# A change to a kernel

A Trainium2 kernel in raw Bass. Each change is traced through the code before it is run; then its result is given, and at the end why.

## The inputs

From the reference program:

~~~python
kernel_name = 'mk_gnn_ffn_d2_gnn_r8_c04f3a'
~~~

The reference program's inputs, by name, type and shape:

~~~text
x: float32 [1250, 768]
src: int32 [20000]
dst: int32 [20000]
L0_gnn_W0: float32 [768, 768]
L0_gnn_al0: float32 [12, 64]
L0_gnn_ar0: float32 [12, 64]
L0_gnn_b0: float32 [768]
L0_gnn_W1: float32 [768, 768]
L0_gnn_al1: float32 [12, 64]
L0_gnn_ar1: float32 [12, 64]
L0_gnn_b1: float32 [768]
L0_gnn_W2: float32 [768, 768]
L0_gnn_al2: float32 [1, 768]
L0_gnn_ar2: float32 [1, 768]
L0_gnn_b2: float32 [768]
L0_ffn_router_w: float32 [8, 768]
L0_ffn_w1: float32 [8, 256, 768]
L0_ffn_w2: float32 [8, 768, 256]
L1_gnn_W1: float32 [768, 2048]
L1_gnn_a1_src: float32 [4, 512]
L1_gnn_a1_dst: float32 [4, 512]
L1_gnn_b1: float32 [2048]
L1_gnn_W2: float32 [2048, 768]
L1_gnn_a2_src: float32 [1, 768]
L1_gnn_a2_dst: float32 [1, 768]
L1_gnn_b2: float32 [768]
L1_ffn_Wg: float32 [768, 8]
L1_ffn_W1: float32 [8, 768, 384]
L1_ffn_b1: float32 [8, 384]
L1_ffn_W2: float32 [8, 384, 768]
L1_ffn_b2: float32 [8, 768]
~~~

## The kernel

This version passes the check below. Parts that the changes do not touch are left out, as marked.

~~~python
from contextlib import ExitStack
import numpy as np
import concourse.bass as bass
from concourse import mybir
F32 = mybir.dt.float32
BF16 = mybir.dt.bfloat16
I16 = mybir.dt.int16
I32 = mybir.dt.int32
ALU = mybir.AluOpType
ACT = mybir.ActivationFunctionType
AX = mybir.AxisListType
N = 1250
P = 125
T = N // P
HALF = N // 2
HT = T // 2
# ... lines 17 to 22 left out
EX = 8
# ... lines 24 to 26 left out
RING = 4
YG = 6
ROWS = 120
OUTPUTS = ([(0, t) for t in range(YG)] + [(1, 0), (1, 1), (1, 2), (0, 6), (1, 3), (0, 7), (1, 4), (0, 8), (1, 5), (0, 9)]
           + [(1, t) for t in range(6, T)])
SLOPE = 0.2
ST = 128
# ... lines 34 to 39 stand in the diff
LAST_ADD_AT = [1, 3, 5, 7, 9]
LAST_HEADS = 10
LAST_MORE = 2 * (len(LAST_ADD_AT) - len(ADD_AT))
ADDS, TURNS = 2 * len(ADD_AT), 2 * (T - len(ADD_AT))
FIRST_LEAN = [0, 1, 2, 3, 4, 5, 7, 9]
MORE = len(FIRST_LEAN) - len(ADD_AT)
FIRST_BLOCK = 6
# ... lines 47 to 49 left out
TURN_BANK, BACK_BANK = 7, 6
# ... lines 51 to 60 left out
def heads_before(h, each, first):
    return 0 if isinstance(h, int) and h == 0 else each * (h - 1) + first
def split(total, parts):
    out, at = [], 0
# ... lines 65 to 70 left out
class Step:
# ... lines 72 to 78 left out
    def enter(self, i, per_round):
        self.kept = self.base + self.k
        self.base, self.k, self.per = self.kept + i * per_round, 0, per_round
    def leave(self, rounds):
        assert self.k == self.per, (self.k, self.per)
        self.base, self.k = self.kept + rounds * self.per, 0
class Gat:
    def __init__(self, name, heads, width, k_tiles, prep, spill, add_z, signals, before):
        self.inner = before if before is not None and before.batched else None
# ... lines 88 to 104 left out
        banks = 2 * heads if self.batched else T * heads
        own = not self.batched
        laid = heads - own
        of_rest = [n - (u == 0) for u, n in enumerate(of)]
# ... lines 109 to 120 left out
        self.since = {k: [0, 0] if isinstance(v, list) else 0 for k, v in self.totals.items()}
        if before is not None:
            for k in self.totals:
                had, more = before.since[k], before.totals[k]
                self.since[k] = [x + y for x, y in zip(had, more)] if isinstance(had, list) else had + more
# ... lines 126 to 170 left out
class Moe:
    def __init__(self, name, inner, balanced, bias, sem, yg_in, yg_free, before):
        self.name, self.I, self.IC, self.balanced, self.bias = name, inner, inner // 128, balanced, bias
# ... lines 174 to 182 left out
        self.exp_in = s("exp_in")
        self.exped = s("exped")
        self.probs = s("probs")
        self.imp_ready = s("imp_ready")
        self.picked = s("picked")
        self.counts = s("counts")
        self.placed = s("placed")
        self.gates = s("gates")
        self.xn_out = s("xn_out", 2)
        self.list_ready = s("list_ready")
        self.listed = s("listed")
# ... lines 194 to 205 left out
        self.yg_in, self.yg_free, self.before = yg_in, yg_free, before
        self.y_done = s("y_done")
        self.stored = s("stored")
def graph_transformer(nc, A, out):
    ctx = ExitStack()
    with ctx:
# ... lines 212 to 216 left out
        def sb(name, shape, dt=F32):
            return ctx.enter_context(nc.sbuf_tensor(name, shape, dt))
        AT = sb("edge_counts", [P, T, N], I16)
# ... lines 220 to 230 left out
        def carve(at, parts, width):
            assert at + width <= ARENA, (at, width)
            return arena[0:parts, at:at + width]
        P_AT, P_W = 0, 12500
        Z_AT, Z_W = P_AT + P_W, 10260
# ... lines 236 to 240 left out
        KEPT_AT = Z_AT + T * 513
        MADE_AT = KEPT_AT + 304
        YG_AT = MADE_AT + 2 * 2048
# ... lines 244 to 246 left out
        banks = [psum[:, i * 512:(i + 1) * 512] for i in range(8)]
        def dram(name, shape, dt=F32):
# ... lines 249 to 316 left out
        for n, L in enumerate(layers):
# ... lines 318 to 327 left out
            if L.spill:
                L.xin = [carve(XN_AT + u * L.K, P, L.K) for u in range(2)]
                at = YG_AT + YG * C
# ... lines 331 to 333 left out
            if L.prep == "elu":
                L.low = [carve(at + u * L.K, P, L.K) for u in range(2)]
                at += 2 * L.K
                L.xbias = carve(Z_AT + T * 12 * 65 if L.inner is not None else at, P, L.K)
# ... lines 338 to 344 left out
            vectors_at = MADE_AT if L.spill else S_AT - 2 * L.F
            L.al_b = [carve(vectors_at + u * L.F, P, L.F).rearrange("p (h d) -> p h d", h=L.H) for u in range(2)]
            at = S_AT
            if L.H > 1:
                L.elb = [carve(at + u * N, P, N) for u in range(2)]
                at += 2 * N
            if L.batched:
                L.erb = [carve(at + u * N, P, N) for u in range(2)]
                at += 2 * N
# ... lines 354 to 356 left out
                L.elt = carve(at, 24, N)
                at += 4 * HALF
                L.rb2 = [carve(at + u * N, P, N) for u in range(2)]
                at += 2 * N
                L.row = [carve(Z_AT + T * 12 * 65, P, N), L.rb2[0]]
                L.sums = carve(Z_AT + T * 12 * 65, 65, HALF)
                L.last_sums = [carve(P_AT + CK * C + half * HALF, 65, HALF) for half in range(2)]
            else:
                L.rb = [carve(at + u * 2 * N, P, 2 * N).rearrange("p (r d) -> p r d", r=2) for u in range(min(2, L.H))]
                at += 2 * N * min(2, L.H)
                L.row = [L.rb[0][:, r, :] for r in range(2)]
# ... lines 368 to 380 left out
            else:
                assert at <= ACC_AT
            if L.spill:
                L.elt = carve(at, 24, N)
            if L.batched:
                L.z = carve(Z_AT, P, T * L.H * 65).rearrange("p (t h f) -> p t h f", t=T, h=L.H)
                L.z_ones = L.z[:, :, :, 64:65]
            elif L.spill:
                L.zh = [carve(Z_AT + u * T * 513, P, T * 513).rearrange("p (t f) -> p t f", t=T) for u in range(2)]
                held = (L.H - 1) * L.D
                L.stage = [carve(ACC_AT + u * held, P, held).rearrange("p (h f) -> p h f", h=L.H - 1) for u in range(2)]
            else:
                L.z = carve(Z_AT, P, T * (C + 1)).rearrange("p (t f) -> p t f", t=T)
# ... lines 394 to 397 left out
        for n, M in enumerate(moes):
# ... lines 399 to 408 left out
            if n == 0:
                at = weights_at(Z_AT, 1)
                M.xg = carve(at, ST, C)
                M.xgt = carve(at + C, 128, CK * ST).rearrange("p (k n) -> p k n", k=CK)
                M.ht = carve(at + 2 * C, 128, M.IC * ST).rearrange("p (k n) -> p k n", k=M.IC)
                assert at + 2 * C + M.IC * ST <= KEPT_AT
                M.y = carve(XN_AT, ST, C)
                xt_late = P_AT + 2 * layers[3].F
                at = weights_at(P_AT + 9 * layers[3].F // 2, 0)
            else:
                at = weights_at(P_AT, 1)
                xt_late = at
                M.xg = carve(at, ST, C)
                M.xgt = carve(at + C, 128, CK * ST).rearrange("p (k n) -> p k n", k=CK)
                M.y = carve(at + 2 * C, ST, C)
                M.ht = carve(at + 3 * C, 128, M.IC * ST).rearrange("p (k n) -> p k n", k=M.IC)
                at = weights_at(at + 3 * C + M.IC * ST, 0)
                M.b2s = [carve(Z_AT + 2 * T * ST + u * C, ST, C) for u in range(2)]
                assert Z_AT + 2 * T * ST + 2 * C <= KEPT_AT
            assert at <= Z_AT and xt_late + 2 * CK * P <= P_AT + T * HALF
# ... lines 429 to 434 left out
            M.lower = carve(Z_END + 3 * C, P, P)
            M.lanes = carve(Z_END + 3 * C + P, P, ST)
            assert Z_END + 3 * C + P + ST <= S_AT
            at = XN_AT + 2 * C
            M.wr = carve(at, 128, CK * EX).rearrange("p (k e) -> p k e", k=CK)
            at += CK * EX
            M.steps = carve(at, P, LIST)
            at += LIST
# ... lines 443 to 450 stand in the diff
            M.gate = [carve(at + (2 + k) * T, P, T) for k in range(2)]
            at += 4 * T
            M.span = carve(at, 1, 2 * EX).bitcast(I32)
            at += 2 * EX
            M.list = carve(at, ST, LIST).bitcast(I32)
            M.rows = carve(at + LIST, ST, 1).bitcast(I32)
            at += LIST + 1
            M.onesq = carve(at, P, P)
            assert at + P <= MADE_AT
            at = MADE_AT
            g = [carve(at + j * T * EX, P, T * EX) for j in range(8)]
            at += 8 * T * EX
            M.g = [a.rearrange("p (t e) -> p t e", t=T) for a in g]
# ... lines 464 to 477 stand in the diff
        at = G0 + HALF
        e_nat = [carve(at + j * PER * EP, GROUPS, PER * EP).bitcast(I32) for j in range(2)]
        at += 2 * PER * EP
        e_f = [carve(at + j * PER * EP, GROUPS, PER * EP) for j in range(2)]
        at += 2 * PER * EP
        e_t = carve(at, EP, 2 * PER * GROUPS).rearrange("p (w a j) -> p w a j", w=2, a=PER)
# ... lines 484 to 489 left out
        row = carve(at + 46, 1, 2 * T)
# ... lines 491 to 495 left out
        oh_s = [carve(at + u * HALF, EP, N // 2).bitcast(BF16) for u in range(PER)]
# ... lines 497 to 501 left out
        a_blk = [carve(at + u * N, P, N) for u in range(2)]
        cuts = split(N, 3)
        CUT = (HALF + 1) // 2
        gs = {n: sem("graph_" + n) for n in (
            "in", "float", "et_ready", "et_sb", "ranges", "ranges_t", "zero",
# ... lines 507 to 519 left out
        def graph_sync(e):
# ... lines 521 to 524 left out
            for j, name in enumerate(("dst", "src")):
# ... lines 526 to 529 left out
        def load_vectors(e, L):
            if L.late:
                e.wait_ge(L.v_in, L.since["v_in"] + 16)
            for u, r in enumerate((L.al, L.ar)):
# ... lines 534 to 536 left out
        def load_residual(e, L, M):
# ... lines 538 to 540 left out
            e.dma_start(M.lanes, over(A["lanes"])).then_inc(M.c_in, 16)
            e.dma_start(M.order, over(A["order"])).then_inc(M.c_in, 16)
            e.dma_start(M.steps, over(A["steps"])).then_inc(M.c_in, 16)
            e.dma_start(M.node, A["node_ids"]).then_inc(M.c_in, 16)
            e.dma_start(M.lower, A["before"]).then_inc(M.c_in, 16)
# ... lines 546 to 552 left out
        def load_first_tiles(e, L, tiles):
            for t in tiles:
# ... lines 555 to 557 left out
        def gat_sync(e, L):
# ... lines 559 to 578 left out
            def lay_r2(h, u, i, first, more):
# ... lines 580 to 587 left out
                if not first:
                    e.dma_start(L.rb2[u], over(r_rows[h, T:2 * T, :].rearrange("t p -> (t p)"))).then_inc(L.rb2_in[u], 16)
                for half in range(2):
                    if not first:
# ... lines 592 to 641 left out
        def span(e, M, x):
            return (e.value_load(M.span[0:1, bass.ds(x, 1)], min_val=0, max_val=MAX_TILES),
                    e.value_load(M.span[0:1, bass.ds(x + EX, 1)], min_val=0, max_val=MAX_TILES))
        def all_tiles(e, M):
            return e.value_load(M.span[0:1, 2 * EX - 1:2 * EX], min_val=1, max_val=MAX_TILES)
        def store_rows(e, M, t):
            for lo, hi in ((0, ROWS), (ROWS, P)):
                e.dma_start(by_tile(M.dst)[lo:hi, t, :], M.acc[lo:hi, t, :]).then_inc(M.stored, 16)
        def moe_sync(e, M, following):
            def load_w(x, u):
                e.dma_start(M.w1s[u], M.w1[x, :, :].rearrange("(k p) i -> p k i", p=128)).then_inc(M.w_in[u], 16)
                e.dma_start(M.w2s[u], M.w2[x, :, :].rearrange("(k p) f -> p k f", p=128)).then_inc(M.w_in[u], 16)
                if M.bias:
                    e.dma_start(M.b2s[u], over(A["L1_ffn_b2"][x, :], ST)).then_inc(M.w_in[u], 16)
            e.wait_ge(y_clear, 16 * (MAX_TILES - MIN_TILES))
            def load_piece(k, lo, hi):
                rows = slice(k * 128, (k + 1) * 128)
                e.dma_start(following.w_sb[:, k, lo:hi], following.W[rows, lo:hi]).then_inc(following.w_in[k // 3], 16)
            load_w(0, 0)
            if following is not None:
                for k in (0, 1, 3):
# ... lines 663 to 669 stand in the diff
                    e.wait_ge(M.y_sb, g + 2)
                    apart(e)
                    e.dma_start(y_rows.rearrange("(g p) f -> p g f", p=ST)[:, g, :], M.y).then_inc(M.y_out, 16)
            for x in range(EX):
                store_outputs(x)
                if x < EX - 2:
# ... lines 676 to 766 left out
        def moe_gpsimd(e, M):
            e.wait_ge(y_clear, 16 * (MAX_TILES - MIN_TILES))
            e.wait_ge(M.c_in, 128 if M.bias else 112)
            for u in range(2):
                e.wait_ge(M.xn_out[u], 16 + 16 * HT)
            e.wait_ge(M.listed, 1)
            at = bass.IndirectOffsetOnAxis(ap=M.rows, axis=0)
            e.tensor_copy(M.rows, M.list[:, 0:1]).then_inc(M.rows_ready, 1)
# ... lines 775 to 777 left out
            with e.Fori(0, n) as g:
                e.wait_ge(M.xg_in, 16 * g + 16)
                apart(e)
                e.tensor_copy(M.rows, M.list[:, bass.ds(g + 1, 1)]).then_inc(M.rows_ready, 1)
# ... lines 782 to 785 left out
            last = e.value_load(M.span[0:1, EX - 1:EX], min_val=1, max_val=MAX_TILES)
            e.wait_ge(M.y_out, 16 * last + 16)
            apart(e)
            for m, (k, t) in enumerate(OUTPUTS):
# ... lines 790 to 792 left out
                if m >= YG:
# ... lines 794 to 796 left out
                    else:
                        e.wait_ge(M.yg_free, T * M.before + t0 + 1)
# ... lines 799 to 801 left out
        def _(e):
# ... lines 803 to 810 left out
            with e.Fori(MIN_TILES, MAX_TILES) as g:
                e.dma_start(y_rows.rearrange("(g p) f -> p g f", p=ST)[:, g, :], A["no_outputs"]).then_inc(y_clear, 16)
            for M in moes:
                e.sem_inc(M.xt_ready, 3)
                for u in range(2):
                    e.sem_inc(M.xn_out[u], 16)
# ... lines 817 to 825 left out
        def graph_begin(e):
            e.wait_ge(gs["float"], 2)
# ... lines 828 to 845 left out
        def graph_block(e, b, lo, hi, before):
# ... lines 847 to 851 left out
            with e.Fori(lo, hi) as j:
                for u in range(PER):
                    e.wait_ge(gs["oh"], PER * (before + j) + u + 1)
# ... lines 855 to 879 left out
        def gat_tensor(e, L):
# ... lines 881 to 935 left out
            def project_first():
                before = layers[3]
                e.wait_ge(L.xt_ready, L.since["xt_ready"] + 2 + G)
                e.wait_ge(before.out_done, before.since["out_done"] + 2 + T * before.H)
# ... lines 940 to 1002 left out
            def turn_r(h, u):
                e.wait_ge(L.r_ready, L.since["r_ready"] + h + 1)
                before = h if L.batched else h - 1
                if not isinstance(before, int) or before > 0:
                    e.wait_ge(L.rt_sb, L.since["rt_sb"] + before)
                bank = banks[3 if isinstance(h, int) and h == 0 else TURN_BANK if L.batched else 0]
                e.transpose(bank[0:2 * T, 0:P], small[0:P, 64 + u * 2 * T:64 + (u + 1) * 2 * T], ident[0:P, 0:P]).then_inc(L.rt_ready, 1)
            def stream_tiles(u):
                def sums(d, s):
                    for c, (at, w) in enumerate(L.cols):
# ... lines 1013 to 1015 left out
                for s in range(STREAM_TO):
                    e.wait_ge(L.p_ready, L.since["p_ready"] + 4 + s + 1)
                    for d in range(STREAM):
# ... lines 1019 to 1021 left out
                        sums(d, s)
                for d in range(STREAM):
                    for s in range(STREAM_TO, T):
                        if d == 0:
                            e.wait_ge(L.p_ready, L.since["p_ready"] + 4 + s + 1)
                        ins = sums(d, s)
                    ins.then_inc(L.ag_ready, 1)
            def aggregate(h, u, i, first, last):
                if L.spill and not (isinstance(h, int) and h == 0):
                    e.wait_ge(L.z_in[u], L.since["z_in"][u] + 16 * (i + u))
                for half in range(2):
                    streamed = STREAM if first and half == 0 else 0
# ... lines 1034 to 1037 left out
                    for d in range(streamed, HT):
                        j = half * HT + d
                        e.wait_ge(L.out_done, L.since["out_done"] + T * h + j + 1)
                        for c, (at, w) in enumerate(L.cols):
# ... lines 1042 to 1047 left out
                        if j == 1 and not first and not last:
# ... lines 1049 to 1071 left out
            def turn_back(h, half):
                kept = L.last_sums[half] if h == L.H - 1 else L.sums
# ... lines 1074 to 1077 left out
            def batched_head(h, u, first, last):
                for j in range(2 * T):
# ... lines 1080 to 1089 left out
                    if j % T == BACK_AT and (j > T or not first):
# ... lines 1091 to 1095 left out
                    if j == (TURN_FIRST if first else TURN_EARLY) and not last:
# ... lines 1097 to 1100 left out
                    elif not first:
# ... lines 1102 to 1133 left out
                e.wait_ge(M.xt_ready, 2 * t + g + 2)
                for k in range(4 * g, min(CK, 4 * g + 4)):
                    ins = e.transpose(banks[g][:, (k % 4) * P:(k % 4 + 1) * P],
                                      M.xn[t % 2][:, k * 128:(k + 1) * 128], ident[0:P, 0:P])
                ins.then_inc(M.tp_ready, 1)
            if t > 0:
                route_nodes(e, M, t - 1)
# ... lines 1141 to 1164 stand in the diff
                with e.Fori(lo, hi) as g:
                    e.wait_ge(M.xg_sb, g + 1)
                    apart(e)
                    for ci in range(M.IC):
                        for k in range(CK):
                            ins = e.matmul(banks[6][:, ci * ST:(ci + 1) * ST], M.w1s[u][:, k, ci * 128:(ci + 1) * 128], M.xgt[:, k, :],
# ... lines 1171 to 1196 left out
        def keep_block(e, b):
# ... lines 1198 to 1200 left out
            for c, (at, w) in enumerate(cuts):
# ... lines 1202 to 1209 left out
        def gat_scalar(e, L):
# ... lines 1211 to 1221 left out
            def turned(t, u):
                for g, (k0, n) in enumerate(L.groups):
# ... lines 1224 to 1303 left out
            def copy_row1(half):
                e.wait_ge(L.r_spread, L.since["r_spread"] + half + 1)
                at = half * HALF
                e.activation(L.row[0][:, at:at + 4 * P], banks[0][0:P, 0:4 * P], ACT.Copy)
                e.activation(L.row[0][:, at + 4 * P:at + HALF], banks[4 + 2 * half][0:P, 0:P], ACT.Copy).then_inc(L.row1_sb, 1)
# ... lines 1309 to 1347 left out
            def keep_sums(h, half, last):
# ... lines 1349 to 1352 left out
                kept = L.last_sums[half] if last else L.sums
# ... lines 1354 to 1393 left out
        def moe_scalar(e, M):
# ... lines 1395 to 1397 left out
            def keep(t):
# ... lines 1399 to 1403 left out
                e.dma_start(by_tile(xn_rows)[:, t, :], M.xn[t % 2]).then_inc(M.xn_out[t % 2], 16)
# ... lines 1405 to 1408 left out
                keep(t)
            e.wait_ge(M.exp_in, 1)
            e.activation(M.gflat[0], M.gflat[0], ACT.Exp).then_inc(M.exped, 1)
            def keep_rows(g):
                e.wait_ge(M.xg_ready, g + 1)
                apart(e)
# ... lines 1415 to 1421 stand in the diff
                with e.Fori(lo, hi) as g:
                    if not M.bias:
                        e.wait_ge(M.h_sb, g + 1)
                        apart(e)
                        e.activation(small[0:P, 100:101], M.onesq[:, 0:1], ACT.Silu)
                    e.wait_ge(M.h_ready, g + 1)
                    apart(e)
                    for ci in range(M.IC):
                        src = banks[6][:, ci * ST:(ci + 1) * ST]
# ... lines 1431 to 1450 left out
        def graph_begin_vector(e, st):
# ... lines 1452 to 1454 left out
            for w in range(2):
                e.tensor_copy(e_f[w], e_nat[w]).then_inc(gs["float"], 1)
            e.wait_ge(gs["float"], 2)
            for b in range(T + 1):
                st.wait()
                st.add(e.tensor_scalar(gjunk, e_f[0], b * P - 0.5, None, ALU.is_ge, ALU.add, accum_out=ge[:, b:b + 1]))
# ... lines 1461 to 1463 left out
            st.add(e.tensor_scalar(rng[:, 0:T], has, lim[:, 0:1], None, ALU.mult))
            e.tensor_scalar(rng[:, T:2 * T], has, lim[:, 1:2], None, ALU.mult).then_inc(gs["ranges"], 1)
            e.wait_ge(gs["ranges_t"], 1)
            e.tensor_reduce(red, banks[7][0:2 * T, 0:GROUPS], AX.X, ALU.max).then_inc(gs["ranges"], 1)
            e.wait_ge(gs["ranges_t"], 2)
            st.add(e.tensor_scalar(row[:, 0:T], banks[6][0:1, 0:T], -1.0, float(GROUPS), ALU.mult, ALU.add))
            st.wait()
            st.add(e.tensor_scalar(tab_f[:, 0:T], row[:, 0:T], float(GROUPS - 1), None, ALU.min))
            st.wait()
            st.add(e.tensor_scalar(row[:, T:2 * T], tab_f[:, 0:T], 1.0, None, ALU.add))
            st.wait()
            st.add(e.tensor_tensor(tab_f[:, T:2 * T], row[:, T:2 * T], banks[6][0:1, T:2 * T], ALU.max))
            st.wait()
            st.add(e.tensor_tensor(row[:, 0:T], tab_f[:, T:2 * T], tab_f[:, 0:T], ALU.subtract))
            st.add(e.memset(tab_f[:, 3 * T:4 * T], 0.0))
            st.wait()
            for b in range(1, T):
                st.add(e.tensor_tensor(tab_f[:, 3 * T + b:3 * T + b + 1], tab_f[:, 3 * T + b - 1:3 * T + b], row[:, b - 1:b], ALU.add))
                st.wait()
            st.add(e.tensor_tensor(row[:, 0:T], tab_f[:, 3 * T:4 * T], tab_f[:, 0:T], ALU.subtract))
            st.wait()
            st.add(e.tensor_scalar(tab_f[:, 2 * T:3 * T], row[:, 0:T], float(GROUPS), None, ALU.add))
            st.wait()
            e.tensor_copy(tab, tab_f).then_inc(gs["ranges"], 1)
            st.add(e.tensor_scalar(noti[:, :], ident[0:P, 0:P], 0.0, None, ALU.is_equal))
# ... lines 1489 to 1492 left out
        def one_hots(e, b, lo, hi, before):
            with e.Fori(lo, hi) as j:
                for u in range(PER):
                    e.wait_ge(gs["used"], PER * (before + j) + u + 1)
                    apart(e)
                    e.tensor_scalar(oh_d[u], iota[:, b * P:(b + 1) * P], e_t[:, 0, u, bass.ds(j, 1)], None, ALU.is_equal)
                    e.tensor_scalar(oh_s[u], iota, e_t[:, 1, u, bass.ds(j, 1)], None, ALU.is_equal).then_inc(gs["oh"], 1)
        def graph_bias(e, b):
            e.wait_ge(gs["blk_sb"], b + 1)
            e.tensor_scalar(MB[:, b, :], a_blk[b % 2], 0.0, NONE, ALU.is_equal, ALU.mult).then_inc(gs["bias"], 1)
        def add_loops(e):
            for t in range(T):
                e.tensor_tensor(AT[:, t, t * P:(t + 1) * P], AT[:, t, t * P:(t + 1) * P], ident[0:P, 0:P], ALU.add)
                e.tensor_tensor(MB[:, t, t * P:(t + 1) * P], MB[:, t, t * P:(t + 1) * P], noti[:, :], ALU.mult).then_inc(gs["loops"], 1)
# ... lines 1507 to 1516 left out
        def norm_b(e, st, o, x, u, root, root_at, done):
# ... lines 1518 to 1521 left out
            e.tensor_scalar(o, x, small[0:P, 24 + 2 * u:25 + 2 * u], inv, ALU.subtract, ALU.mult).then_inc(done, 1)
# ... lines 1523 to 1532 left out
        def gat_vector(e, st, L):
# ... lines 1534 to 1648 left out
            e.tensor_scalar(L.el8, L.elr[:, :, 0:L.H], 1.0 - SLOPE, None, ALU.mult).then_inc(L.scaled, 1)
# ... lines 1650 to 1656 left out
            def max_end(h, u):
# ... lines 1658 to 1667 left out
                e.scalar_tensor_tensor(out=r[:, T:2 * T], in0=er, scalar=SLOPE, in1=v[1], op0=ALU.mult, op1=ALU.subtract).then_inc(L.r_ready, 1)
# ... lines 1669 to 1686 left out
            def copy_row2(half):
# ... lines 1688 to 1692 left out
                e.tensor_copy(L.row[1][:, at + 4 * P:at + HALF], banks[5 + 2 * half][0:P, 0:P]).then_inc(L.row2_sb, 1)
# ... lines 1694 to 1704 left out
            def weights(h, j):
# ... lines 1706 to 1711 left out
                counts = AT[:, s, half * HALF:(half + 1) * HALF]
                if L.batched:
                    e.scalar_tensor_tensor(out=Ph[half][:, s, :], in0=L.ex[j % 4], scalar=2.0, in1=counts,
                                           op0=ALU.min, op1=ALU.mult).then_inc(L.p_ready, 1)
                    return
                e.scalar_tensor_tensor(out=Ph[half][:, s, :], in0=L.e[j % 2], scalar=2.0,
                                       in1=counts, op0=ALU.min, op1=ALU.mult).then_inc(L.p_ready, 1)
            rds = [small[0:P, 110 + half * HT:110 + (half + 1) * HT] for half in range(2)]
            def finish(h, half, tiles=range(HT)):
                rd = rds[half if L.batched else 0]
                if L.batched:
                    e.wait_ge(L.back, L.since["back"] + 2 * h + half + 1)
                    sums = banks[BACK_BANK][0:P, 0:HT * 65].rearrange("p (t f) -> p t f", t=HT)
# ... lines 1725 to 1729 left out
                    e.tensor_tensor(o, sums[:, :, 0:64], rd.rearrange("p (t o) -> p t o", o=1).to_broadcast([P, HT, 64]),
                                    ALU.mult).then_inc(L.out_done, 1)
# ... lines 1732 to 1773 left out
            def norm_nodes(j):
# ... lines 1775 to 1781 left out
                e.wait_ge(M.xn_out[u], 16 * (j // 2 + 1))
                norm_b(e, st, M.xn[u], x, u, M.mid, j + 1, M.prepped)
            def add_r2(h, u, i, j):
                half, s = j // T, j % T
                if lean_block(h, j):
# ... lines 1787 to 1790 left out
                    e.scalar_tensor_tensor(out=L.ex[j % 4], in0=L.row[0][:, 0:HALF], scalar=L.el8[:, s, h:h + 1], in1=L.row[1][:, 0:HALF],
# ... lines 1792 to 1801 left out
            def batched_head(h, u, i, first, more):
                if first:
# ... lines 1804 to 1810 left out
                for j in range(2 * T):
                    if first:
# ... lines 1813 to 1825 left out
                    if first and j == 1:
# ... lines 1827 to 1829 left out
                    if not first and j == FINISH_AT_BLOCK:
# ... lines 1831 to 1843 left out
            def head(h, u, first, last, i):
                at = 0
                lean(h, u, i, 0)
                for j in range(2 * T):
                    if j + 1 < 2 * T:
                        lean(h, u, i, j + 1)
                    if first and j == 1:
# ... lines 1851 to 1857 left out
                    before, half = (h, 0) if j >= T else (None if first else h - 1, 1)
                    at_block = FIRST_AT if first and half == 0 else FINISH_AT
                    if before is not None and j % T in at_block:
                        finish(before, half, at_block[j % T])
# ... lines 1862 to 1899 left out
        def add_outputs(e, M, t):
            lo = OUTPUTS.index((1, t - 1)) + 1 if t else 0
            for m in range(lo, OUTPUTS.index((1, t)) + 1):
                k, own = OUTPUTS[m]
                e.wait_ge(M.yg_in[m % YG], 16 * (M.before * -(-(2 * T - m % YG) // YG) + m // YG + 1))
                a = M.acc[:, own, :]
                if k:
                    e.wait_ge(M.yg_free, T * M.before + own + 1)
                ins = e.scalar_tensor_tensor(out=a, in0=M.yg[m % YG], scalar=M.gate[k][:, own:own + 1], in1=a, op0=ALU.mult, op1=ALU.add)
                ins.then_inc(M.y_done if k else M.yg_free, 1)
        def moe_vector(e, st, M):
            g, flat, col = M.g, M.gflat, M.col
            wide = lambda c: c.rearrange("p (t o) -> p t o", o=1).to_broadcast([P, T, EX])
            order = M.order.rearrange("p (o e) -> p o e", o=1).to_broadcast([P, T, EX])
            def step(ins):
# ... lines 1915 to 1999 stand in the diff
            for k in range(2):
                step(e.tensor_tensor(col[2], picked[0], col[k], ALU.mult))
                step(e.tensor_tensor(col[3], picked[1], col[1 - k], ALU.mult))
# ... lines 2003 to 2009 stand in the diff
                apart(e)
                for c in range(2):
                    o, src = M.y[:, c * (C // 2):(c + 1) * (C // 2)], banks[2 + c][:, 0:C // 2]
                    if M.bias:
                        ins = e.tensor_tensor(o, src, M.b2s[u][:, c * (C // 2):(c + 1) * (C // 2)], ALU.add)
                    else:
# ... lines 2016 to 2021 left out
            with e.Fori(0, EX // 2) as i:
                for u in range(2):
                    lo, hi = span(e, M, 2 * i + u)
                    with e.Fori(lo, hi) as g:
# ... lines 2026 to 2042 left out
def kernel(**inputs):
    import concourse.bacc as bacc
    from concourse.bass_utils import run_bass_kernel_spmd as run
    a = {n: np.ascontiguousarray(inputs[n]) for n in _KEEP}
    a["L0_router"] = np.ascontiguousarray(np.asarray(inputs["L0_ffn_router_w"]).T)
    a["L0_w1"] = np.ascontiguousarray(np.asarray(inputs["L0_ffn_w1"]).transpose(0, 2, 1))
    a["L0_w2"] = np.ascontiguousarray(np.asarray(inputs["L0_ffn_w2"]).transpose(0, 2, 1))
    a["L1_b1"] = np.ascontiguousarray(np.asarray(inputs["L1_ffn_b1"]).reshape(EX, -1, 128).transpose(2, 0, 1))
    a["ident"] = np.eye(128, dtype=np.float32)
# ... lines 2052 to 2061 stand in the diff
    aps = {n: nc.dram_tensor(f"in_{n}", v.shape, mybir.dt.from_np(v.dtype), kind="ExternalInput").ap() for n, v in a.items()}
    out = nc.dram_tensor("out_x", (N, C), F32, kind="ExternalOutput").ap()
    graph_transformer(nc, aps, out)
    r = run(nc, [{f"in_{n}": v for n, v in a.items()}], core_ids=[0])
    return r.results[0]["out_x"]
~~~

## The check

Each version is built for the chip and then run in the instruction-level simulator with its race detector on. The run must end, and the outputs must be finite and agree with the reference within bounds. A version can fail by a data race, a semaphore race, a deadlock, NaN or inf, wrong values, a read of memory that it has not written, or a refusal by the build. The simulator fills memory that was never written with NaN and refuses most reads of bytes that still belong to an earlier tile.

## Change 1, to the kernel above

~~~diff
--- before.py
+++ after.py
@@ -34,6 +34,7 @@
 MAX_TILES = (2 * N) // ST + EX
 MIN_TILES = -(-2 * N // ST)
 LIST = 32
+ROUND = 1.5 * 2.0 ** 23 * ST
 DECAY_STEP = 1.0 - 0.9
 BAL_EPS = 0.01
 ADD_AT = [3, 7, 9]
@@ -443,8 +444,8 @@
             M.order = carve(at, P, EX)
             M.run = carve(at + EX, P, EX)
             at += 2 * EX
-            M.node = carve(at, P, 2 * T)
-            at += 2 * T
+            M.node = carve(at, P, 2 * T + 1)
+            at += 2 * T + 1
             M.b1 = carve(at, 128, EX * M.IC).rearrange("p (e c) -> p e c", e=EX)
             at = KEPT_AT
             M.slot_i = carve(at, P, 2 * T).bitcast(I32)
@@ -464,14 +465,25 @@
             M.gflat = g
             M.col = [carve(at + j * T, P, T) for j in range(4)]
             at += 4 * T
-            M.above = carve(at, P, 2 * T * LIST)
-            at += 2 * T * LIST
-            M.per = [carve(at + j * EX, P, EX) for j in range(4)]
-            at += 4 * EX
+            M.above = carve(at, P, 2 * T * EX)
+            at += 2 * T * EX
+            M.ends = carve(at, P, 2 * EX)
+            at += 2 * EX
+            M.sums = carve(at, P, 3 * (EX // 2 + EX))
+            at += 3 * (EX // 2 + EX)
             M.slot, M.tile, M.row = [carve(at + j * 2 * T, P, 2 * T) for j in range(3)]
             at += 6 * T
-            M.in_tile = M.above.rearrange("p (s k) -> p s k", s=2 * T)
-            M.in_row = carve(Z_AT, P, 2 * T * ST).rearrange("p (s k) -> p s k", s=2 * T)
+            M.taken = carve(MADE_AT + 4 * T * EX, P, 2 * T * EX).rearrange("p (k f) -> p k f", k=2)
+            M.sel = carve(at, P, T * EX // 2).bitcast(BF16)
+            at += T * EX // 2
+            M.lower_b = carve(at, P, 64).bitcast(BF16)[:, 0:P]
+            M.ones_b = carve(at + 64, P, 64).bitcast(BF16)[:, 0:P]
+            at += 128
+            M.planes = PLANES = 3
+            M.marks = carve(at, P, T * PLANES * LIST).bitcast(BF16).rearrange("p (s w k) -> p s w k", s=2 * T, w=PLANES)
+            at += T * PLANES * LIST
+            assert at <= YG_AT
+            M.in_row = carve(Z_AT, P, T * ST).bitcast(BF16).rearrange("p (s k) -> p s k", s=2 * T)
             M.yg = [carve(YG_AT + v * C, P, C) for v in range(YG)]
         G0 = S_AT + 2 * C + 2 * CK * P + C
         iota = carve(G0, P, N // 2).bitcast(I16)
@@ -663,7 +675,7 @@
                     load_piece(k, 0, following.F)
                 e.wait_ge(M.listed, 1)
             load_w(1, 1)
-            e.wait_ge(M.placed, 1)
+            e.wait_ge(M.placed, 3)
             def store_outputs(x):
                 lo, hi = span(e, M, x)
                 with e.Fori(lo, hi) as g:
@@ -1141,24 +1153,34 @@
         def moe_tensor(e, M):
             turn_nodes(e, M, T - 1)
             route_nodes(e, M, T - 1).then_inc(M.lg_ready, 1)
-            if M.balanced:
-                e.wait_ge(M.probs, 1)
-                e.matmul(banks[3][0:P, 0:T * EX], M.onesq, M.gflat[1], start=True, stop=True).then_inc(M.imp_ready, 1)
             e.wait_ge(M.picked, 1)
-            e.matmul(banks[4][0:P, 0:T * EX], M.lower, M.gflat[7], start=True, stop=True)
-            e.matmul(banks[4][0:P, T * EX:2 * T * EX], M.onesq, M.gflat[7], start=True, stop=True).then_inc(M.counts, 1)
+            count = lambda lo, hi: banks[4][0:P, lo * EX:hi * EX]
+            taken = lambda lo, hi: M.sel[:, lo * EX:hi * EX]
+            e.matmul(count(0, T), M.lower_b, taken(0, T), start=True, stop=False)
+            e.matmul(count(T, T + 1), M.ones_b, taken(T - 1, T), start=True, stop=False)
+            e.matmul(count(1, T), M.ones_b, taken(0, T - 1), start=False, stop=False)
+            for j in range(2, T + 1):
+                ins = e.matmul(count(j, T + 1), M.ones_b, taken(0, T + 1 - j), start=False, stop=(j == T))
+            ins.then_inc(M.counts, 1)
             def transposes_of(g):
                 e.wait_ge(M.xg_in, 16 * g + 16)
                 apart(e)
                 for k in range(CK):
                     ins = e.transpose(banks[k // 4][:, (k % 4) * ST:(k % 4 + 1) * ST], M.xg[:, k * 128:(k + 1) * 128], ident[:, :])
                 ins.then_inc(M.xg_ready, 1)
-            e.wait_ge(M.placed, 1)
+            listed = M.marks[:, :, 0:2, :]
             for j in range(2 * T):
-                ins = e.matmul(banks[5][:, 0:LIST], M.in_row[:, j, :], M.in_tile[:, j, :], start=(j == 0), stop=(j == 2 * T - 1))
+                if j % T == 0:
+                    e.wait_ge(M.placed, 1 + j // T)
+                ins = e.matmul(banks[5][:, 0:2 * LIST], M.in_row[:, j, :], listed[:, j, :, :].rearrange("p w k -> p (w k)"),
+                               start=(j == 0), stop=(j == 2 * T - 1))
             ins.then_inc(M.list_ready, 1)
+            if M.balanced:
+                e.wait_ge(M.probs, 1)
+                e.matmul(banks[3][0:P, 0:T * EX], M.onesq, M.gflat[1], start=True, stop=True).then_inc(M.imp_ready, 1)
+            transposes_of(0)
+            e.wait_ge(M.placed, 3)
             e.wait_ge(M.gates, 1)
-            transposes_of(0)
             def expert(x, u, i):
                 e.wait_ge(M.w_in[u], M.loads * (i + 1))
                 lo, hi = span(e, M, x)
@@ -1415,7 +1437,7 @@
                 e.activation(M.xgt[:, 0:4, :], banks[0][:, 0:4 * ST].rearrange("p (k n) -> p k n", k=4), ACT.Copy)
                 e.activation(M.xgt[:, 4:CK, :], banks[1][:, 0:(CK - 4) * ST].rearrange("p (k n) -> p k n", k=CK - 4),
                              ACT.Copy).then_inc(M.xg_sb, 1)
-            e.wait_ge(M.placed, 1)
+            e.wait_ge(M.placed, 3)
             keep_rows(0)
             def expert(x):
                 lo, hi = span(e, M, x)
@@ -1915,85 +1937,82 @@
                 st.add(ins)
                 st.wait()
             step(e.memset(M.onesq, 1.0))
+            step(e.memset(M.ones_b, 1.0))
+            step(e.tensor_copy(M.lower_b, M.lower))
+            step(e.memset(M.sums, 0.0))
             e.wait_ge(M.lg_ready, 1)
             lg = banks[7][0:P, 0:T * EX].rearrange("p (t e) -> p t e", t=T)
-            step(e.tensor_reduce(col[0], lg, AX.X, ALU.max))
-            e.tensor_tensor(g[0], lg, wide(col[0]), ALU.subtract).then_inc(M.exp_in, 1)
+            def pick(p, top, taken):
+                step(e.tensor_reduce(top, p, AX.X, ALU.max))
+                step(e.tensor_tensor(g[2], p, wide(top), ALU.is_equal))
+                step(e.tensor_tensor(g[2], g[2], order, ALU.mult))
+                step(e.tensor_reduce(col[1], g[2], AX.X, ALU.max))
+                step(e.tensor_tensor(taken, order, wide(col[1]), ALU.is_equal))
+            pick(lg, col[2], g[4])
+            step(e.scalar_tensor_tensor(out=g[3], in0=g[4], scalar=-3.0e38, in1=lg, op0=ALU.mult, op1=ALU.add))
+            pick(g[3], col[0], g[5])
+            e.tensor_tensor(M.sel, flat[4], flat[5], ALU.add).then_inc(M.picked, 1)
+            e.tensor_tensor(g[0], lg, wide(col[2]), ALU.subtract).then_inc(M.exp_in, 1)
+            e.wait_ge(M.counts, 1)
+            before = banks[4][0:P, 0:T * EX].rearrange("p (t e) -> p t e", t=T)
+            n = banks[4][0:P, T * EX:(T + 1) * EX]
+            pad = EX // 2
+            sums = [M.sums[:, j * (pad + EX):(j + 1) * (pad + EX)] for j in range(3)]
+            rows_n = sums[0][:, pad:pad + EX]
+            first, end = M.ends[:, 0:EX], M.ends[:, EX:2 * EX]
+            step(e.tensor_scalar(rows_n, n, (ST - 1) / 2, ROUND, ALU.add, ALU.add))
+            step(e.tensor_scalar(rows_n, rows_n, -ROUND, float(ST), ALU.add, ALU.max))
+            for j in range(3):
+                o = end if j == 2 else sums[j + 1][:, pad:pad + EX]
+                step(e.tensor_tensor(o, sums[j][:, pad:pad + EX], sums[j][:, pad - 2 ** j:pad - 2 ** j + EX], ALU.add))
+            step(e.tensor_tensor(first, end, rows_n, ALU.subtract))
+            step(e.tensor_tensor(g[2], before, first.rearrange("p (o e) -> p o e", o=1).to_broadcast([P, T, EX]), ALU.add))
+            step(e.tensor_tensor(M.above.rearrange("p (k f) -> p k f", k=2), M.taken,
+                                 flat[2].rearrange("p (o f) -> p o f", o=1).to_broadcast([P, 2, T * EX]), ALU.mult))
+            step(e.tensor_reduce(M.slot, M.above.rearrange("p (s e) -> p s e", e=EX), AX.X, ALU.add))
+            wide_s = lambda a, n: a.rearrange("p (s o) -> p s o", o=1).to_broadcast([P, a.shape[1], n])
+            wide_k = lambda a, m: a.rearrange("p (o k) -> p o k", o=1).to_broadcast([P, m, a.shape[1]])
+            step(e.tensor_scalar(M.tile, M.slot, -(ST - 1) / 2, ROUND, ALU.add, ALU.add))
+            step(e.scalar_tensor_tensor(out=M.row, in0=M.tile, scalar=-ROUND, in1=M.slot, op0=ALU.add, op1=ALU.subtract))
+            step(e.tensor_tensor(M.marks[:, :, 2, :], wide_s(M.tile, LIST), wide_k(M.steps, 2 * T), ALU.is_equal))
+            step(e.tensor_tensor(M.marks[:, :, 1, :], M.marks[:, :, 2, :], wide_s(M.node[:, 0:2 * T], LIST), ALU.mult))
+            step(e.tensor_scalar(M.marks[:, :, 0, :], M.marks[:, :, 2, :], M.node[:, 2 * T:2 * T + 1], None, ALU.mult))
+            for u in range(2):
+                e.wait_ge(M.xn_out[u], 16 + 16 * HT)
+            for k in range(2):
+                e.tensor_tensor(M.in_row[:, k * T:(k + 1) * T, :], wide_s(M.row[:, k * T:(k + 1) * T], ST), wide_k(M.lanes, T),
+                                ALU.is_equal).then_inc(M.placed, 1)
+            e.tensor_scalar(M.span[0:1, :], M.ends[0:1, :], 1.0 / ST, None, ALU.mult).then_inc(M.placed, 1)
             e.wait_ge(M.exped, 1)
             step(e.tensor_reduce(col[1], g[0], AX.X, ALU.add))
             step(e.reciprocal(col[2], col[1]))
             e.tensor_tensor(g[1], g[0], wide(col[2]), ALU.mult).then_inc(M.probs, 1)
             e.wait_ge(M.probs, 1)
-            def pick(p, taken):
-                step(e.tensor_reduce(col[0], p, AX.X, ALU.max))
-                step(e.tensor_tensor(g[2], p, wide(col[0]), ALU.is_equal))
-                step(e.tensor_tensor(g[2], g[2], order, ALU.mult))
-                step(e.tensor_reduce(col[1], g[2], AX.X, ALU.max))
-                step(e.tensor_tensor(taken, order, wide(col[1]), ALU.is_equal))
-            pick(g[1], g[3])
-            step(e.scalar_tensor_tensor(out=flat[4], in0=flat[3], scalar=-2.0, in1=flat[1], op0=ALU.mult, op1=ALU.add))
-            pick(g[4], g[5])
-            e.tensor_tensor(g[7], g[3], g[5], ALU.add).then_inc(M.picked, 1)
-            e.wait_ge(M.counts, 1)
-            inside, tiles = [banks[4][0:P, j * T * EX:(j + 1) * T * EX].rearrange("p (t e) -> p t e", t=T) for j in range(2)]
-            n, tile_n, end, first = M.per
-            step(e.memset(g[2][:, 0, :], 0.0))
-            for t in range(1, T):
-                step(e.tensor_tensor(g[2][:, t, :], g[2][:, t - 1, :], tiles[:, t - 1, :], ALU.add))
-            step(e.tensor_tensor(n, g[2][:, T - 1, :], tiles[:, T - 1, :], ALU.add))
-            step(e.tensor_tensor(g[2], g[2], inside, ALU.add))
-            most = -(-N // ST)
-            above = M.above[:, 0:EX * most].rearrange("p (e k) -> p e k", e=EX)
-            step(e.tensor_tensor(above, n.rearrange("p (e o) -> p e o", o=1).to_broadcast([P, EX, most]),
-                                 M.steps[:, 0:most].rearrange("p (o k) -> p o k", o=1).to_broadcast([P, EX, most]), ALU.is_gt))
-            step(e.tensor_reduce(tile_n, above, AX.X, ALU.add))
-            step(e.tensor_scalar(tile_n, tile_n, 1.0, None, ALU.max))
-            step(e.tensor_copy(end[:, 0:1], tile_n[:, 0:1]))
-            for x in range(1, EX):
-                step(e.tensor_tensor(end[:, x:x + 1], end[:, x - 1:x], tile_n[:, x:x + 1], ALU.add))
-            step(e.tensor_tensor(first, end, tile_n, ALU.subtract))
-            step(e.tensor_copy(M.span[0:1, 0:EX], first[0:1, :]))
-            step(e.tensor_copy(M.span[0:1, EX:2 * EX], end[0:1, :]))
-            step(e.tensor_scalar(first, first, float(ST), None, ALU.mult))
-            step(e.tensor_tensor(g[2], g[2], first.rearrange("p (o e) -> p o e", o=1).to_broadcast([P, T, EX]), ALU.add))
-            for k, taken in enumerate((g[3], g[5])):
-                step(e.tensor_tensor(g[4], g[2], taken, ALU.mult))
-                step(e.tensor_reduce(M.slot[:, k * T:(k + 1) * T], g[4], AX.X, ALU.add))
-            wide_s = lambda a, n: a.rearrange("p (s o) -> p s o", o=1).to_broadcast([P, 2 * T, n])
-            wide_k = lambda a, n: a.rearrange("p (o k) -> p o k", o=1).to_broadcast([P, 2 * T, n])
-            above = M.above[:, 0:2 * T * MAX_TILES].rearrange("p (s k) -> p s k", s=2 * T)
-            step(e.tensor_tensor(above, wide_s(M.slot, MAX_TILES), wide_k(M.steps[:, 1:1 + MAX_TILES], MAX_TILES), ALU.is_ge))
-            step(e.tensor_reduce(M.tile, above, AX.X, ALU.add))
-            step(e.tensor_scalar(M.tile, M.tile, float(ST), None, ALU.mult))
-            step(e.tensor_tensor(M.row, M.slot, M.tile, ALU.subtract))
-            step(e.tensor_tensor(M.in_tile, wide_s(M.tile, LIST), wide_k(M.steps, LIST), ALU.is_equal))
-            step(e.tensor_tensor(M.in_tile, M.in_tile, wide_s(M.node, LIST), ALU.mult))
-            for u in range(2):
-                e.wait_ge(M.xn_out[u], 16 + 16 * HT)
-            e.tensor_tensor(M.in_row, wide_s(M.row, ST), wide_k(M.lanes, ST), ALU.is_equal).then_inc(M.placed, 1)
+            e.wait_ge(M.placed, 3)
             ends = [M.slot[:, k * T:(k + 1) * T] for k in range(2)]
+            e.wait_ge(M.list_ready, 1)
+            e.scalar_tensor_tensor(out=M.list, in0=banks[5][:, LIST:2 * LIST], scalar=float(P), in1=banks[5][:, 0:LIST],
+                                   op0=ALU.mult, op1=ALU.add).then_inc(M.listed, 1)
             for k, op in enumerate((ALU.min, ALU.max)):
                 step(e.tensor_tensor(M.tile[:, k * T:(k + 1) * T], ends[0], ends[1], op))
             step(e.tensor_copy(M.slot_i, M.tile))
-            e.wait_ge(M.list_ready, 1)
-            e.tensor_copy(M.list, banks[5][:, 0:LIST]).then_inc(M.listed, 1)
             if M.balanced:
-                step(e.tensor_tensor(g[4], g[7], g[1], ALU.mult))
+                step(e.tensor_tensor(flat[3], M.sel, flat[1], ALU.mult))
                 e.wait_ge(M.imp_ready, 1)
                 step(e.tensor_reduce(M.run, banks[3][0:P, 0:T * EX].rearrange("p (t e) -> p e t", t=T), AX.X, ALU.add))
                 step(e.tensor_scalar(M.run, M.run, -1.0, DECAY_STEP, ALU.add, ALU.mult))
                 step(e.tensor_scalar(M.run, M.run, 1.0, BAL_EPS, ALU.add, ALU.add))
                 step(e.reciprocal(M.run, M.run))
-                step(e.tensor_tensor(g[0], g[4], M.run.rearrange("p (o e) -> p o e", o=1).to_broadcast([P, T, EX]), ALU.mult))
+                step(e.tensor_tensor(g[0], g[3], M.run.rearrange("p (o e) -> p o e", o=1).to_broadcast([P, T, EX]), ALU.mult))
                 step(e.tensor_reduce(col[0], g[0], AX.X, ALU.add))
                 step(e.reciprocal(col[1], col[0]))
                 e.tensor_tensor(g[6], g[0], wide(col[1]), ALU.mult).then_inc(M.gates, 1)
             else:
-                e.tensor_tensor(g[6], g[7], g[1], ALU.mult).then_inc(M.gates, 1)
+                e.tensor_tensor(flat[6], M.sel, flat[1], ALU.mult).then_inc(M.gates, 1)
             e.wait_ge(M.gates, 1)
-            for k, taken in enumerate((g[3], g[5])):
-                step(e.tensor_tensor(g[4], g[6], taken, ALU.mult))
-                step(e.tensor_reduce(M.row[:, k * T:(k + 1) * T], g[4], AX.X, ALU.add))
+            step(e.tensor_tensor(M.above.rearrange("p (k f) -> p k f", k=2), M.taken,
+                                 flat[6].rearrange("p (o f) -> p o f", o=1).to_broadcast([P, 2, T * EX]), ALU.mult))
+            step(e.tensor_reduce(M.row, M.above.rearrange("p (s e) -> p s e", e=EX), AX.X, ALU.add))
             picked = [M.row[:, k * T:(k + 1) * T] for k in range(2)]
             step(e.tensor_tensor(col[0], ends[0], ends[1], ALU.is_lt))
             step(e.tensor_tensor(col[1], ends[0], ends[1], ALU.is_gt))
@@ -2003,7 +2022,7 @@
                 step(e.tensor_tensor(M.gate[k], col[2], col[3], ALU.add))
             if M is moes[0]:
                 add_loops(e)
-            e.wait_ge(M.placed, 1)
+            e.wait_ge(M.placed, 3)
             def copy_outputs(g, u):
                 e.wait_ge(M.y_ready, g + 1)
                 e.wait_ge(M.y_out, 16 * g + 16)
@@ -2052,10 +2071,10 @@
     a["spread"] = np.concatenate([np.eye(P), np.ones((1, P))]).astype(np.float32)
     a["nodes"] = np.arange(N, dtype=np.int16)
     a["order"] = np.arange(EX, 0, -1).astype(np.float32)
-    a["lanes"] = np.arange(ST).astype(np.float32)
+    a["lanes"] = -np.arange(ST).astype(np.float32)
     a["no_outputs"] = np.zeros((ST, C), np.float32)
-    a["steps"] = (ST * np.arange(LIST)).astype(np.float32)
-    a["node_ids"] = np.ascontiguousarray(np.tile(np.arange(N).reshape(T, P).T, (1, 2))).astype(np.float32)
+    a["steps"] = (ST * np.arange(LIST) + ROUND).astype(np.float32)
+    a["node_ids"] = np.concatenate([np.tile(np.arange(T), (P, 2)), np.arange(P)[:, None]], 1).astype(np.float32)
     a["before"] = np.triu(np.ones((P, P), np.float32), 1)
     a["group_limits"] = np.stack([GROUPS - np.arange(GROUPS), 1 + np.arange(GROUPS)], 1).astype(np.float32)
     nc = bacc.Bacc("TRN2", target_bir_lowering=False, num_devices=1)
~~~

### Trace

1. Hunks in order, with N=1250, P=125, T=10, EX=8, ST=128.
 - Constants: `ROUND = 1.5 * 2.0 ** 23 * ST` is new.
 - `M.node` grows from 20 to 21 columns.
 - Arena at MADE_AT: `M.above`, `M.ends`, `M.sums`, `M.taken` (over g[4], g[5]), bf16 `M.sel`, `M.lower_b`, `M.ones_b` and `M.marks`. `M.in_row` becomes bf16.
 - Sync, scalar and the vector tail: `placed` threshold 1 becomes 3.
 - Tensor: counting moves to bank 4 columns 0:88, the list to bank 5 columns 0:64, and the bank 3 matmul moves after the list.
 - Vector: picks from logits, a shifted prefix sum, rounding instead of comparisons, three `placed` increments, and a list built from two PSUM halves.
 - Host: negated `lanes`, offset `steps`, split `node_ids`.

2. Arena sizes, in fp32 columns from MADE_AT: g 640, col 680, above 840, ends 856, sums 892, slot/tile/row 952, sel 992, lower_b and ones_b 1120, marks 2080. YG_AT is at 4096. `M.taken` starts at 4*80=320, so it is exactly g[4], g[5]. `M.sel` holds 40 words = 80 bf16. `M.in_row` holds 1280 words = 20*128 bf16. `M.marks` holds 960 words = 20*3*32 bf16. The shapes close.

3. Does the rounding work? ROUND is 1.5*2^30, where one fp32 step is 128. With n=128, 128+63.5=191.5 rounds to 128. With n=129, 192.5 rounds to 256. With n=0, 63.5 rounds to 0 and max gives 128. For tiles, slot 127 gives 63.5, hence 0, and slot 128 gives 64.5, hence 128. `M.row` is tile minus slot, 0 to -127, matching the negated lanes. `steps` is ROUND+128k, exact in fp32. Closed.

4. Prefix sum: pad=4 and blocks are 12 wide. Shifts 1, 2 and 4 read columns 3, 2 and 0 onward, and the pads are zero from `step(e.memset(M.sums, 0.0))`. The third pass writes `end`. `first` is `end - rows_n`. The span is ends/128, an exact integer. Closed.

5. Waits. Vector increments `placed` twice for `in_row` and once for the span. Tensor takes 1 at j=0 and 2 at j=10, then gives `list_ready`. Vector needs `exped` (scalar, after `exp_in`), gives `probs`, waits for `list_ready`, then gives `listed`. Tensor waits for `probs`, gives `imp_ready`, then waits for `xg_in`, which follows `listed`. Vector's `gates` needs only `imp_ready`. No cycle is visible. Gpsimd reads the span after `listed`, which vector gives after `placed` 3.

6. `step(e.tensor_copy(M.lower_b, M.lower))` now stands before `e.wait_ge(M.lg_ready, 1)`. `M.lower` comes by DMA under `c_in`. No vector wait on `c_in` is printed. The earlier vector lines and `route_nodes` are left out, so this race is possible but undecided.

7. The counting group, bank 4, all on partitions 0:125 (four quadrants):
 - A: `e.matmul(count(0, T), M.lower_b, taken(0, T), start=True, stop=False)`, columns 0:80.
 - B: `e.matmul(count(T, T + 1), M.ones_b, taken(T - 1, T), start=True, stop=False)`, columns 80:88.
 - C: `e.matmul(count(1, T), M.ones_b, taken(0, T - 1), start=False, stop=False)`, columns 8:80.
 Does B's start touch A's columns? The Trainium skill's PSUM page says that a start matmul clears the written bits of the whole 2 KiB bank in the quadrants written, not only of its own columns. After A, bits 0:80 are set. After B, only bits 80:88 are set, while A's data stays. C then finds bits 8:80 clear, so it overwrites. The in-tile ranks from `lower_b` are lost for t=1 to 9.

8. The remaining trips. j=2 writes count(2,11), columns 16:88, whose bits are all set, so it adds. j=5 adds to columns 40:88. j=10 adds tile 0 to column block 10. Block 10 is the full total, so `n` is right. Block 0 keeps A's ranks. Block t (t≥1) holds the totals of tiles 0 to t-1 with no rank inside the tile. The old pair of start matmuls did not accumulate afterwards, so the clear was harmless there.

9. Consequence. All nodes of tile t that take expert e get the same slot. Each tile has 250 picks over 8 experts, so by pigeonhole at least one expert has 32 or more picks. For tile 1 these nodes have ids 125 to 249, and their one list entry should have been a single id.

10. The list matmul sums over partitions: plane 0 gives sum of p, plane 1 gives sum of t. For 32 nodes of tile 1, the combination 125*32 + sum(p) is at least 4000+496 = 4496. Tile 9 gives 125*9*32 = 36000 or more. Node rows run from 0 to 1249.

11. The combining line is `e.scalar_tensor_tensor(out=M.list, in0=banks[5][:, LIST:2 * LIST], ..., in1=banks[5][:, 0:LIST])`. Both tensor inputs lie in PSUM. The same PSUM page says that a VectorE instruction may take at most one tensor from PSUM, and that the second reads as zeros with no error. Even so, the entry is 125*sum(t), at least 4000 for that slot, and ids would be wrong even with right counts. Whether the builder refuses this is not stated by the skill.

12. Who uses the entry? Gpsimd copies it to `M.rows` and uses `bass.IndirectOffsetOnAxis(ap=M.rows, axis=0)` for the gather of node rows. An index of 4000 or more leaves a table of 1250 nodes. The gather's own line, with any bounds setting, is left out. If it clamps or skips, the values are wrong or stale instead.

13. Remaining operands. Marks hold t up to 9 and p up to 124, exact in bf16. Both sides of each bf16 matmul are bf16. `M.sel` holds 0 or 1. Gates use `flat[6]`, and `M.row` is rewritten only after `placed` 3. These close.

14. Weighing. The start flag of B breaks the counts on every schedule. The two-PSUM read is a second certain rule violation, which would come earlier only if the build refuses it. The early read of `M.lower` is only possible. A likely effect of the broken counts is a gather index far past the node rows. The forecast is an access out of bounds, with wrong values as the next likeliest form.

Verdict before the run: it reads memory that it has not written, or goes out of bounds (chance of passing: 6 in 100).

### Result

The version was refused by the build.

~~~text
AssertionError: scalar_tensor_tensor: in0 and in1 cannot both be in PSUM; an instruction reads at most one non-scalar input from PSUM (copy one to SBUF first)
  line 2083, in kernel: graph_transformer(nc, aps, out)
  line 2048, in graph_transformer: @block.vector
  line 2053, in _: moe_vector(e, st, moes[0])
  line 1994, in moe_vector: e.scalar_tensor_tensor(out=M.list, in0=banks[5][:, LIST:2 * LIST], scalar=float(P), in1=banks[5][:, 0:LIST],
~~~

## Trying a fix

Step 11 names the refused line: `in0=banks[5][:, LIST:2 * LIST]` and `in1=banks[5][:, 0:LIST]` are two PSUM tensors. One half must pass through SBUF. Step 7 names the hidden fault, the second `start=True` in bank 4. No other printed instruction has two PSUM inputs.

~~~diff
--- before.py
+++ after.py
@@ -467,4 +467,5 @@
             at += 4 * T
             M.above = carve(at, P, 2 * T * EX)
+            M.list_t = carve(at, ST, LIST)
             at += 2 * T * EX
             M.ends = carve(at, P, 2 * EX)
@@ -1158,5 +1159,5 @@
             taken = lambda lo, hi: M.sel[:, lo * EX:hi * EX]
             e.matmul(count(0, T), M.lower_b, taken(0, T), start=True, stop=False)
-            e.matmul(count(T, T + 1), M.ones_b, taken(T - 1, T), start=True, stop=False)
+            e.matmul(count(T, T + 1), M.ones_b, taken(T - 1, T), start=False, stop=False)
             e.matmul(count(1, T), M.ones_b, taken(0, T - 1), start=False, stop=False)
             for j in range(2, T + 1):
@@ -1992,5 +1993,6 @@
             ends = [M.slot[:, k * T:(k + 1) * T] for k in range(2)]
             e.wait_ge(M.list_ready, 1)
-            e.scalar_tensor_tensor(out=M.list, in0=banks[5][:, LIST:2 * LIST], scalar=float(P), in1=banks[5][:, 0:LIST],
+            step(e.tensor_copy(M.list_t, banks[5][:, LIST:2 * LIST]))
+            e.scalar_tensor_tensor(out=M.list, in0=M.list_t, scalar=float(P), in1=banks[5][:, 0:LIST],
                                    op0=ALU.mult, op1=ALU.add).then_inc(M.listed, 1)
             for k, op in enumerate((ALU.min, ALU.max)):
~~~

The copy goes through `step`, so the combine reads finished SBUF data and one PSUM tensor. `M.list_t` takes 32 of the 160 columns of `M.above`, idle between the slot reduction and the gates. With one start in bank 4, columns 80:88 are overwritten once and columns 8:80 add to the ranks. The early copy of `M.lower` remains a possible race, since no printed vector wait covers its DMA. A pass is more likely than not. Chance of passing: 66 in 100.

The patched version passed the check.

The run confirms that the patched version builds and passes; it was not run on a chip. The patch cures the refusal: the combine now has one PSUM input. It keeps the two planes and adds only one copy with its wait. The changed `start` flag was not run alone, so that hunk is unproven by the run. `M.list_t` shares columns with `M.above`, which no printed line uses between the slot reduction and the gates.

## Why change 1 failed

The rule that decides the case is the one on the Trainium skill's PSUM page: a VectorE instruction may take at most one tensor input from PSUM. The build enforces it while the instructions are being made, before any simulation. Before the change, `e.tensor_copy(M.list, banks[5][:, 0:LIST])` had a single PSUM input, because one plane held the whole node id. Splitting the id into two planes created the second input.

On a chip. The build refuses this version, so no program exists and nothing reaches a chip.

The trace in hindsight. Step 11 found the instruction and the rule, then left open whether the builder refuses it. Step 14 ranked it second and forecast an out-of-bounds gather. Its assumption was that an operand form the rule forbids would be built and run. The printed check lists "a refusal by the build" among the ways to fail, and each version is built before it is run, so a build refusal precedes every runtime effect. Step 14 also rested on the gather, whose own line is left out, as step 12 said.

The second fault, steps 7 and 8, holds on recount by the PSUM page, but no run reached it. The patched version does not have it, since B there has `start=False`. Step 6's suspicion about `M.lower` stays undecided in the print. That copy is untouched by the patch, and the race detector reported nothing in the passing run.

To carry over. When a change gives a VectorE instruction two tensor inputs, count those that lie in PSUM, whichever slices or banks they come from; pointer scalars do not count. Except in the `MATCH_VALUE_LOAD` + `FIND_INDEX_8` and `MATCH_VALUE_LOAD` + `MATCH_REPLACE_8` pairs, whose inputs do not count either, more than one is refused at build, ahead of any fault that needs a run.
